# Transformer block with causal attention, convolutional cross-mixing and quantized gated feed-forward

A Trainium2 kernel in raw Bass, and a series of changes to it. Each change is traced through the code, then its result is given.

The kernel runs eight batches of 128 tokens through causal attention, a cross stage that convolves pairwise key products with a Toeplitz matrix, and a gated feed-forward whose weights are decoded from codes and scales. The five engines run hand-ordered instruction streams, and explicit counting semaphores order every exchange between them. The tensor engine multiplies 16-bit high and low parts into eight PSUM banks. The scalar engine evacuates banks and evaluates Exp and Gelu, while vector and gpsimd compute residual parts, statistics and products. SBUF regions and PSUM banks are reused as small rings, each guarded by a count that its last reader raises.

## The inputs

The reference program's inputs, by name, type and shape:

~~~text
x: float32 [8, 128, 256]
ctx_2048: float32 [8, 128, 256]
L0_attn_Wq: float32 [256, 256]
L0_attn_Wk: float32 [256, 256]
L0_attn_Wv: float32 [256, 256]
L0_attn_Wo: float32 [256, 256]
L0_xattn_ssm_kernel: float32 [16, 256]
L0_xattn_D: float32 [16]
L0_ffn_gate_W_packed: int32 [2048, 128]
L0_ffn_gate_scales: float32 [2048, 8]
L0_ffn_up_W_packed: int32 [2048, 128]
L0_ffn_up_scales: float32 [2048, 8]
L0_ffn_down_W_packed: int32 [256, 1024]
L0_ffn_down_scales: float32 [256, 64]
~~~

## The kernel

This version passes the check below. Parts that the changes do not touch are left out, as marked.

~~~python
from contextlib import ExitStack
import concourse.bass as bass
from concourse import mybir
F32, F16, BF16, I32 = mybir.dt.float32, mybir.dt.float16, mybir.dt.bfloat16, mybir.dt.int32
F8, U8 = mybir.dt.float8e4, mybir.dt.uint8
ACT = mybir.ActivationFunctionType
ALU = mybir.AluOpType
AX = mybir.AxisListType
P = 128
B = 8
D = 256
CHUNKS = D // P
H = 16
DH = D // H
HD = 8
NPAIR = 5
NSLOT = 8
DIAG = 11
YROW = 52
MLP = 2048
STEPS = MLP // D
UNITS = STEPS * 4
RW = 4
HALF = 512
EPS = 1e-5
SCALE = 1.0 / 128 ** 0.5
NEG = -1.0e30
W_GAIN = 16.0
MAX_GAIN = 8.0
DECODE_GAIN = 2.0 ** 6 * W_GAIN
UP_SCALE = 1.0 / W_GAIN
def build(nc, x_d, ctx_d, wqkv_d, wo_d, ker_d, skip_d, gu_scale_d, down_scale_d, codes_d, out_d):
    scr = nc.dram_tensor("qk_scratch", (2, 2, 2, DH, H, HALF), F16, kind="Internal").ap()
    kscr = nc.dram_tensor("kscr", (H, 384, 2), F16, kind="Internal").ap()
    ctx = ExitStack()
    with ctx:
        def sb(name, shape, dt=F32):
            return ctx.enter_context(nc.sbuf_tensor(name, shape, dt))
        def sem(name):
            return ctx.enter_context(nc.semaphore(name))
        def view(ap, dims, offset=0):
            return bass.AP(ap.tensor, ap.offset + offset, [list(ap.ap[0])] + [list(d) for d in dims])
        X = sb("X", [P, B, D])
        XN = sb("XN", [P, B, D])
# ... lines 45 to 53 left out
        KVR = 4
        KV = arena[:, 3072:5632].bitcast(F16).rearrange("p (r m s n) -> p r m s n", r=KVR, m=2, s=2)
        T = arena[:, 5632:9728].bitcast(F16).rearrange("p (h l s) -> p h l s", h=H, s=2)
        KPR = 2
# ... lines 58 to 60 left out
        Z = arena[:, 0:4096].rearrange("p (r n) -> p r n", r=2)
# ... lines 62 to 64 left out
        SOON = 2
        def codes(j):
            return (spare[:, 0:768] if j < SOON else arena[:, 5632 + 768 * (j % 2):6400 + 768 * (j % 2)]).bitcast(I32)
        def scales(j):
            return spare[:, 768:1536] if j < SOON else arena[:, 7168 + 768 * (j % 2):7936 + 768 * (j % 2)]
        def bits(j):
            return (xh32[:, 0:384] if j < SOON else arena[:, 8704:9088]).bitcast(I32)
        def bits2(j):
            return (xl32[:, 0:768] if j < SOON else arena[:, 4608:5376]).bitcast(I32)
# ... lines 74 to 79 left out
        QK = sb("QK", [P, 2, 2, H // 2, HALF], F16)
        late = QK[:, 0].rearrange("p a b c -> p (a b c)").bitcast(F32)
        VR = 4
        val = late[:, 0:2048].rearrange("p (r t) -> p r t", r=VR)
        IR = 4
# ... lines 85 to 87 left out
        PR = 4
        PT = sb("PT", [P, PR, 4, P])
# ... lines 90 to 99 left out
        oT = sb("oT", [P, 2, CHUNKS, P])
        qx = sb("qx", [P, 2, 2 * H, 16])
        R = sb("R", [P, 2, 2 * H, HD])
        stats = sb("stats", [P, B, 6])
        mv = sb("mv", [P, B, 2])
        veps = sb("veps", [P, B])
        shift = sb("shift", [P, B])
        rstd = sb("rstd", [P, B])
        nhalf = sb("nhalf", [P, B])
        mx = sb("mx", [P, 2, H])
        ms = sb("ms", [P, 2, H])
        mp = sb("mp", [P, 2, 2 * H], F16)
        mT = sb("mT", [2 * H, 2, P], F16)
        em = sb("em", [P, 4, H])
        ident = sb("ident", [P, P])
        identb = sb("identb", [P, P], BF16)
        identh = sb("identh", [P, P], F16)
        later = sb("later", [P, P])
        above = sb("above", [P, 65], BF16)
# ... lines 119 to 121 left out
        psum = ctx.enter_context(nc.psum_tensor("bank", [P, 8, 512], F32))
# ... lines 123 to 140 left out
        s_scr = [sem(f"s_scr{i}") for i in range(4)]
        s_pack = [[sem(f"s_pack{g}{k}") for k in range(2)] for g in range(2)]
        s_v, s_vs = sem("s_v"), sem("s_vs")
        s_tap = sem("s_tap")
        s_kscr = sem("s_kscr")
        s_kv = [sem("s_kv0"), sem("s_kv1")]
        s_kvh = sem("s_kvh")
        s_kvl = [sem("s_kvl0"), sem("s_kvl1")]
        s_y, s_ys = [sem(f"s_y{c}") for c in range(2)], [sem(f"s_ys{c}") for c in range(2)]
        s_s, s_max = sem("s_s"), sem("s_max")
        s_mch = sem("s_mch")
        s_em = sem("s_em")
        s_mpt = sem("s_mpt")
        s_mt = sem("s_mt")
        s_ms, s_mhi = sem("s_ms"), sem("s_mhi")
        s_rows = [sem(f"s_rows{r}") for r in range(2)]
        s_minus = sem("s_minus")
        s_stt = sem("s_stt")
        s_exp, s_pv = sem("s_exp"), sem("s_pv")
# ... lines 160 to 174 left out
        CONV_EARLY = 8
        EARLY = 4
        DECODE_AHEAD = 7
        WARM = (13, 2, 1)
        ORDER = ([(j, n, g) for g in range(2) for j in range(EARLY) for n in range(2)]
                 + [(j, n, g) for j in range(EARLY, STEPS) for n in range(2) for g in range(2)])
        last_of = {j: u for u, (j, _, _) in enumerate(ORDER)}
        def late_decode(u, at):
            j, rest = divmod(u - at + DECODE_AHEAD, 4)
            return [j] if rest == 0 and EARLY <= j < STEPS else []
        def lo_done(u):
            return (s_ilv, u + 1) if u < 2 * EARLY - 1 else (s_il, u - 2 * EARLY + 2)
        def conv_bank(h, lc):
            return bank[2 + (2 * h + lc) % 4] if h < CONV_EARLY else bank[6 + lc]
        def head_group(g):
            return g % 2, [4 * (g // 2) + j for j in range(4)]
        def load_codes(q, j):
            r = j % 2
            if j == 0:
                q.wait_ge(s_xt, 4)
            if j == SOON:
                for lc in range(2):
                    q.wait_ge(s_y[lc], H)
            before = j - 1 if j < SOON else j - 2
            if before >= 0:
                q.wait_ge(s_w32, 2 * (before + 1))
            q.dma_start(codes(j), codes_d[j]).then_inc(s_code[r], 16)
            q.dma_start(scales(j)[:, 0:512], bass.AP(
                gu_scale_d.tensor, gu_scale_d.offset + j * 8 * 512,
                [[512, 8], [0, 16], [1, 512]])).then_inc(s_code[r], 16)
            q.dma_start(scales(j)[:, 512:768], bass.AP(
                down_scale_d.tensor, down_scale_d.offset + j * 8 * D,
                [[D, 8], [0, 16], [1, D]])).then_inc(s_code[r], 16)
        @block.sync
        def _(sp):
            def load_x(pr, n):
                sp.dma_start(X[:, 2 * pr:2 * pr + 2 * n, :],
                             x_d[2 * pr:2 * pr + 2 * n].rearrange("b t d -> t b d")).then_inc(s_x[pr], 16)
            def load_w(w):
                sp.dma_start(wqkv32[:, :, w, :],
                             wqkv_d[w].rearrange("(c p) n -> p c n", p=P)).then_inc(s_w[w], 16)
            def load_ctx(m):
                sp.dma_start(kx[:, m], ctx_d[m]).then_inc(s_ctx[m], 16)
            def load_skip():
                sp.dma_start(taps[:, :], ker_d).then_inc(s_skip, 16)
                sp.dma_start(skip[:, :], bass.AP(skip_d.tensor, skip_d.offset,
                                                 [[1, H], [1, 1]])).then_inc(s_skip, 16)
            def store_taps():
                sp.wait_ge(s_tap, 3)
                sp.dma_start(kscr, taps16[:, :, :]).then_inc(s_kscr, 16)
            def load_toeplitz(g):
                sp.wait_ge(s_kscr, 16)
                sp.dma_start(T[:, 8 * g:8 * g + 8, :, :].rearrange("p h l s -> p h (l s)"),
                             bass.AP(kscr.tensor, kscr.offset + 2 + 8 * g * 768,
                                     [[2, P], [768, 8], [1, 2 * D]])).then_inc(s_toep[g], 16)
            def load_wo():
                sp.dma_start(wo[:, :, :], wo_d.rearrange("(c p) n -> p c n", p=P)).then_inc(s_w[3], 16)
            def fill_minus():
                sp.wait_ge(s_const, 2)
                for g in range(2):
                    for par in range(2):
                        sp.dma_start(QK[64 * par + 48:64 * par + 50, g, 1],
                                     view(minus, [[0, H // 2], [1, HALF]])).then_inc(s_minus, 16)
            def store_qk(g, k, m):
                sp.wait_ge(s_qkl, 4 * g + 2 * k + m + 1)
                for part in range(2):
                    sp.dma_start(scr[g, k, part, :, 8 * m:8 * m + 8],
                                 nat[g][k][:, m, part, :]).then_inc(s_scr[2 * g + k], 16)
            def pack_qk(g, k):
                sp.wait_ge(s_scr[2 * g + k], 64)
                for par in range(2):
                    for first, parts, row in ((0, 2, 0), (0, 1, 32)) if k == 0 else ((0, 1, 0), (0, 2, 16)):
# ... lines 247 to 250 left out
            def max_rows(b):
                sp.wait_ge(s_mt, b + 1)
                for par in range(2):
                    rows = 64 * par + 48
                    sp.dma_start(QK[rows:rows + 2, b // 4, 0, :, P * (b % 4):P * (b % 4) + P],
                                 mT[H * par:H * par + H, b % 2, :]).then_inc(s_rows[b % 2], 16)
            def early_codes(j):
                load_codes(sp, j)
# ... lines 259 to 289 left out
            max_rows(3)
            early_codes(2)
            max_rows(4)
            early_codes(3)
            max_rows(5)
            max_rows(6)
            max_rows(7)
            for j in range(EARLY, STEPS):
                load_codes(sp, j)
            for b, n in ((0, 2), (2, 2), (4, 2), (6, 1)):
                sp.wait_ge(s_fin, b + n)
                sp.dma_start(out_d[b:b + n].rearrange("b t d -> t b d"), XN[:, b:b + n, :]).then_inc(s_out, 16)
            sp.wait_ge(s_out, 16 * 5)
        @block.gpsimd
        def _(pool):
            g_ = nc.gpsimd
            z = [0]
            def own(ins):
                z[0] += 1
                ins.then_inc(s_zero, 1)
                pool.wait_ge(s_zero, z[0])
            own(g_.memset(ident[:, :], 0.0))
            g_.affine_select(out=ident[:, :], in_=ident[:, :], compare_op=ALU.not_equal, fill=1.0, base=0,
                             pattern=[[-1, P]], channel_multiplier=1).then_inc(s_const, 1)
            own(g_.memset(nhalf[:, :], -0.5))
            g_.memset(minus, -MAX_GAIN).then_inc(s_const, 1)
            def rstds(ln, n0, n):
                if ln == 0:
                    own(g_.tensor_scalar(veps[:, n0:n0 + n], mv[:, n0:n0 + n, 1], EPS, None, ALU.add))
                    g_.tensor_tensor(rstd[:, n0:n0 + n], veps[:, n0:n0 + n], nhalf[:, n0:n0 + n],
                                     ALU.pow).then_inc(s_rstd[ln], n)
                else:
                    own(g_.tensor_tensor(rstd[:, n0:n0 + n], veps[:, n0:n0 + n], nhalf[:, n0:n0 + n], ALU.pow))
                    g_.tensor_scalar(shift[:, n0:n0 + 1], mv[:, n0:n0 + 1, 0], rstd[:, n0:n0 + 1], -1.0,
                                     ALU.mult, ALU.mult).then_inc(s_rstd[ln], 1)
            def rstd_x(n0, n):
                pool.wait_ge(s_mv[0], n0 + n)
                rstds(0, n0, n)
            def make_ones():
                g_.memset(vaug[:, :, :, DH:DH + 1], 1.0).then_inc(s_const, 1)
            rstd_x(0, 2)
            make_ones()
# ... lines 332 to 343 left out
            def products(h):
                m = 1
                if h >= KPR:
                    pool.wait_ge(s_kvl[1], h - KPR + 1)
                a = kx[:, m, :, h, :]
                g_.tensor_tensor(
                    view(kvp[:, h % KPR, m, :], [[40, B], [8, NPAIR], [1, HD]]),
                    view(a, [[12 * H, B], [0, NPAIR], [1, HD]]),
                    view(a, [[12 * H, B], [1, NPAIR], [1, HD]]), ALU.mult).then_inc(s_kv[1], 1)
            def kv_lo(h):
                pool.wait_ge(s_kvh, h + 1)
                g_.tensor_tensor(KV[:, h % KVR, 1, 1, :], kvp[:, h % KPR, 1, :], KV[:, h % KVR, 1, 0, :],
                                 ALU.subtract).then_inc(s_kvl[1], 1)
            pool.wait_ge(s_ctx[1], 16)
            for h in range(KPR):
                products(h)
# ... lines 360 to 368 left out
            def max_pieces(b):
                r = b % 2
                pool.wait_ge(s_mhi, b + 1)
                hi = view(mp[:, r], [[16, 2], [4, 2], [1, 4]])
                lo = view(mp[:, r], [[16, 2], [4, 2], [1, 4]], 8)
                by_half = [[4, 2], [8, 2], [1, 4]]
                g_.tensor_tensor(lo, view(ms[:, r], by_half), hi, ALU.subtract).then_inc(s_mch, 1)
            def conv_products(b, lc):
                r = b % 2
                if lc == 0:
                    pool.wait_ge(s_qx, b + 1)
                    if b >= 2:
                        pool.wait_ge(s_r, 2 * (b - 1))
                if b == 0:
                    pool.wait_ge(s_ys[lc], 2 * H)
                rows, convolved, q = 1024 * lc, YROW * (B * lc + b), 16 * H * lc
                every = [2 * B * YROW, H]
                g_.tensor_tensor(view(Z[:, r], [[64, H], [1, NPAIR], [NSLOT, HD]], rows),
                                 view(Ys[:, 0, 0], [every, [DIAG, NPAIR], [1, HD]], convolved),
                                 view(qx[:, r], [[16, H], [1, NPAIR], [1, HD]], q), ALU.mult).then_inc(s_z, 1)
                g_.tensor_tensor(view(Z[:, r], [[64, H], [1, 3], [NSLOT, HD]], rows + NPAIR),
                                 view(Ys[:, 0, 0], [every, [DIAG - 1, 3], [1, HD]], convolved + DIAG - 1),
                                 view(qx[:, r], [[16, H], [-1, 3], [1, HD]], q + 7), ALU.mult).then_inc(s_z, 1)
            def decode_scale(j, nib):
                if nib == 0:
                    pool.wait_ge(s_bits, 5 * j + 5)
                    pool.wait_ge(s_code[j % 2], 48 * (j // 2 + 1))
                    if j == 0:
                        pool.wait_ge(s_v, B)
                    else:
                        pool.wait_ge(s_ffl, j)
                g_.tensor_tensor(W32[:, nib, :], bits(j)[:, 192 * nib:192 * nib + 192].bitcast(F8),
                                 scales(j), ALU.mult).then_inc(s_w32, 1)
            def act_lo(u):
                pool.wait_ge(s_ih, u + 1)
                if u >= IR:
                    pool.wait_ge(s_down, u - IR + 1)
                g_.tensor_tensor(il[:, u % IR], val[:, u % VR], ih[:, u % IR], ALU.subtract).then_inc(s_il, 1)
            def rstd_cross(b):
                pool.wait_ge(s_veps[1], b + 1)
                rstds(1, b, 1)
            def rstd_ffn(b):
                pool.wait_ge(s_veps[2], b + 1)
                rstds(2, b, 1)
            kv_lo(0)
# ... lines 414 to 496 left out
        def _(sc):
            s_ = nc.scalar
            def weight_hi(w):
                sc.wait_ge(s_w[w], 16)
                s_.activation(wqkvh[:, :, w, :], wqkv32[:, :, w, :], ACT.Copy).then_inc(s_wh, 1)
            def x_hi(pr):
                sc.wait_ge(s_xt, pr + 1)
                s_.activation(xTh[:, :, 256 * pr:256 * pr + 256].rearrange("p c (b t) -> p b c t", b=2),
                              bank[pr % 2][:, :].rearrange("p (b c t) -> p b c t", b=2, c=2),
                              ACT.Copy).then_inc(s_xth, 1)
            def q_hi(g, n):
                sc.wait_ge(s_qk, 4 * g + n + 1)
                s_.activation(nat[g][n // 2][:, n % 2, 0, :], bank[2 + n][:, :],
                              ACT.Copy).then_inc(s_qkh, 1)
            def v_out(b):
                sc.wait_ge(s_v, b + 1)
                s_.activation(vaug[:, b, :, 0:DH],
                              bank[6 + b % 2][:, 0:D].rearrange("p (h d) -> p h d", h=H),
                              ACT.Copy).then_inc(s_vs, 1)
            def kv_hi(h):
                for m in range(2):
                    sc.wait_ge(s_kv[m], h + 1)
                    if h >= KVR:
                        sc.wait_ge(s_y[m], h - KVR + 1)
                s_.activation(KV[:, h % KVR, :, 0, :], kvp[:, h % KPR, :, :], ACT.Copy).then_inc(s_kvh, 1)
            def conv_out(h, lc):
                sc.wait_ge(s_y[lc], h + 1)
                s_.activation(view(Ys[:, h, lc], [[YROW, B], [DIAG, NPAIR], [1, HD]]),
                              conv_bank(h, lc)[:, 0:320].rearrange("p (b d m) -> p b d m", b=B, d=NPAIR),
                              ACT.Copy).then_inc(s_ys[lc], 1)
                s_.activation(view(Ys[:, h, lc], [[YROW, B], [DIAG, 3], [1, 3]], HD),
                              view(conv_bank(h, lc)[:, 0:320], [[40, B], [HD, 3], [1, 3]], HD + 5),
                              ACT.Copy).then_inc(s_ys[lc], 1)
            def max_hi(b):
                sc.wait_ge(s_ms, b + 1)
                if b >= 2:
                    sc.wait_ge(s_mpt, b - 1)
                s_.activation(view(mp[:, b % 2], [[16, 2], [4, 2], [1, 4]]),
                              view(ms[:, b % 2], [[4, 2], [8, 2], [1, 4]]), ACT.Copy).then_inc(s_mhi, 1)
                exp_max(b)
            def exp_max(b):
                sc.wait_ge(s_ms, b + 1)
                if b >= 4:
                    sc.wait_ge(s_och, 4 * (b - 4) + 1)
                s_.activation(em[:, b % 4, :], ms[:, b % 2], ACT.Exp, scale=-SCALE * MAX_GAIN).then_inc(s_em, 1)
            def probs(b, p):
                n = 2 * b + p
                sc.wait_ge(s_stt, n + 1)
                if n >= 2:
                    sc.wait_ge(s_pv, 2 * (n - 1))
                s_.activation(PT[:, 2 * (n % 2):2 * (n % 2) + 2].rearrange("p g h t -> p g (h t)"), psum[:, 2:4, :],
                              ACT.Exp, scale=SCALE).then_inc(s_exp, 1)
            def pv_out(b):
                sc.wait_ge(s_pv, 4 * b + 4)
                if b >= 2:
                    sc.wait_ge(s_tok, b - 1)
                else:
                    sc.wait_ge(s_scr[3], 64)
                s_.activation(pvs[:, b % 2, :], bank[4 + b % 2][:, :], ACT.Copy).then_inc(s_pvs, 1)
            def w_hi_step(j):
                sc.wait_ge(s_w32, 2 * (j + 1))
                if j == 0:
                    for n in range(3):
                        sc.wait_ge(s_scr[n], 64)
                if j == 2:
                    sc.wait_ge(s_wl, 3)
                if j >= RW:
                    sc.wait_ge(s_down, last_of[j - RW] + 1)
                s_.activation(Wh[j % RW], W32[:, :, :], ACT.Copy, scale=DECODE_GAIN).then_inc(s_ffh, 1)
            def act_hi(u):
                sc.wait_ge(s_act, u + 1)
                if u >= IR:
                    sc.wait_ge(s_down, u - IR + 1)
                s_.activation(ih[:, u % IR], val[:, u % VR], ACT.Copy).then_inc(s_ih, 1)
            def gate_gelu(u):
                if u == 0:
                    sc.wait_ge(s_s, 2 * B)
                    sc.wait_ge(s_stt, 2 * B)
                sc.wait_ge(s_g, u + 1)
                if u >= VR:
                    sc.wait_ge(*lo_done(u - VR))
                s_.activation(val[:, u % VR], bank[2 * (u % 2)][:, :], ACT.Gelu_apprx_tanh,
                              scale=1.0 / W_GAIN).then_inc(s_gel, 1)
            def ln_apply(ln, b):
                sc.wait_ge(s_x1 if ln == 1 else s_x2, b + 1)
                sc.wait_ge(s_rstd[ln], b + 1)
                if ln == 1 and b == 0:
                    sc.wait_ge(s_w32, 2 * SOON)
                s_.activation(XN[:, b, :], X[:, b, :], ACT.Identity, bias=shift[:, b:b + 1],
                              scale=rstd[:, b:b + 1]).then_inc(s_xn[ln], 1)
            def take_heads(b):
                sc.wait_ge(s_ot, b + 1)
                if b >= 2:
                    sc.wait_ge(s_proj, b - 1)
                s_.activation(oT[:, b % 2], bank[7][:, 0:D].rearrange("p (c t) -> p c t", c=2),
                              ACT.Copy).then_inc(s_ott, 1)
            def take_out(b):
                sc.wait_ge(s_proj, b + 1)
                s_.activation(X[:, b, :], bank[7][:, 0:D], ACT.Copy).then_inc(s_x1, 1)
            def take_max(b):
                sc.wait_ge(s_mpt, b + 1)
                if b >= 2:
                    sc.wait_ge(s_rows[b % 2], 32 * (b // 2))
                s_.activation(mT[:, b % 2, :], bank[7][0:2 * H, 0:P],
                              ACT.Copy).then_inc(s_mt, 1)
            def take_query(b):
                sc.wait_ge(s_qt, b + 1)
                if b >= 2:
                    sc.wait_ge(s_z, 4 * (b - 2) + 4)
                s_.activation(view(qx[:, b % 2], [[16, 2 * H], [HD, 2], [1, HD]]),
                              view(bank[6][:, :], [[HD, 2 * H], [0, 2], [1, HD]]),
                              ACT.Copy).then_inc(s_qx, 1)
            def take_ffn(b):
                sc.wait_ge(s_yt, b + 1)
                s_.activation(xTh[:, :, P * b:P * b + P],
                              bank[7][:, 0:D].rearrange("p (c t) -> p c t", c=2),
                              ACT.Copy).then_inc(s_yth, 1)
            def decode_hi(j):
                w_hi_step(j)
# ... lines 616 to 643 left out
            kv_hi(5)
            conv_out(1, 1)
            conv_out(2, 0)
            kv_hi(6)
            v_out(5)
            conv_out(2, 1)
            kv_hi(7)
            conv_out(3, 0)
            conv_out(3, 1)
            conv_out(4, 0)
            kv_hi(8)
            conv_out(4, 1)
            v_out(6)
            conv_out(5, 0)
            v_out(7)
            conv_out(5, 1)
            kv_hi(9)
            conv_out(6, 0)
            conv_out(6, 1)
            conv_out(7, 0)
            kv_hi(10)
            conv_out(7, 1)
            max_hi(0)
            conv_out(8, 0)
            conv_out(8, 1)
            kv_hi(11)
            take_max(0)
            kv_hi(12)
            conv_out(9, 0)
            conv_out(9, 1)
            conv_out(10, 0)
            max_hi(1)
            conv_out(10, 1)
            conv_out(11, 0)
            conv_out(11, 1)
            kv_hi(13)
            take_max(1)
            probs(0, 0)
            conv_out(12, 0)
            conv_out(12, 1)
            probs(0, 1)
            max_hi(2)
            conv_out(13, 0)
            kv_hi(14)
            kv_hi(15)
            conv_out(13, 1)
            decode_hi(0)
            conv_out(14, 0)
            conv_out(14, 1)
            probs(1, 0)
            max_hi(3)
            conv_out(15, 0)
            conv_out(15, 1)
            probs(1, 1)
            take_max(2)
            pv_out(0)
            pv_out(1)
            max_hi(4)
            take_max(3)
            probs(2, 0)
            take_heads(0)
            probs(2, 1)
            decode_hi(1)
            take_out(0)
            max_hi(5)
            take_heads(1)
            pv_out(2)
            ln_apply(1, 0)
            probs(3, 0)
            take_query(0)
            take_out(1)
            probs(3, 1)
            take_max(4)
            pv_out(3)
            take_heads(2)
            take_out(2)
            probs(4, 0)
            ln_apply(1, 1)
            take_max(5)
            max_hi(6)
            take_query(1)
            probs(4, 1)
            take_heads(3)
            decode_hi(2)
            ln_apply(1, 2)
            max_hi(7)
            take_out(3)
            probs(5, 0)
            take_max(6)
            take_query(2)
            pv_out(4)
            ln_apply(2, 0)
            probs(5, 1)
            ln_apply(1, 3)
            take_max(7)
            probs(6, 0)
            pv_out(5)
            take_ffn(0)
            probs(6, 1)
            take_query(3)
            take_heads(4)
            probs(7, 0)
            ln_apply(2, 1)
            take_out(4)
            take_heads(5)
            pv_out(6)
            take_ffn(1)
            probs(7, 1)
            ln_apply(1, 4)
            take_out(5)
            ln_apply(2, 2)
            take_query(4)
            take_heads(6)
            pv_out(7)
            take_ffn(2)
            take_out(6)
            take_heads(7)
            ln_apply(2, 3)
            take_out(7)
            ln_apply(1, 5)
            take_ffn(3)
            take_query(5)
            gate_gelu(0)
            ln_apply(1, 6)
            gate_gelu(1)
            act_hi(0)
            decode_hi(3)
            act_hi(1)
            gate_gelu(2)
            ln_apply(1, 7)
            take_query(6)
            gate_gelu(3)
            ln_apply(2, 4)
            take_query(7)
            take_ffn(4)
            act_hi(2)
            act_hi(3)
            gate_gelu(4)
            gate_gelu(5)
            act_hi(4)
            gate_gelu(6)
            ln_apply(2, 5)
            act_hi(5)
            take_ffn(5)
            ln_apply(2, 6)
            take_ffn(6)
            ln_apply(2, 7)
            gate_gelu(7)
            take_ffn(7)
            act_hi(6)
            for u in range(2 * EARLY, UNITS):
                gate_gelu(u)
                act_hi(u - 1)
                for j in late_decode(u, 3):
                    w_hi_step(j)
            act_hi(UNITS - 1)
            sc.wait_ge(s_fin, B)
            sc.dma_start(out_d[B - 1], XN[:, B - 1, :]).then_inc(s_out, 16)
        @block.vector
        def _(ve):
            v_ = nc.vector
            def ln_stats(ln, b):
                v_.bn_stats(out=stats[:, b, :], in_=X[:, b, :]).then_inc(s_st[ln], 1)
                ve.wait_ge(s_st[ln], b + 1)
                v_.bn_aggr(out=mv[:, b, :], in_=stats[:, b, :]).then_inc(s_mv[ln], 1)
                if ln > 0:
                    ve.wait_ge(s_mv[ln], b + 1)
                    v_.tensor_scalar(veps[:, b:b + 1], mv[:, b, 1:2], EPS, None, ALU.add).then_inc(s_veps[ln], 1)
            def stats_x(b):
                if b in (0, 2, 4):
                    ve.wait_ge(s_x[b // 2], 16)
                ln_stats(0, b)
            def apply_x(b):
                ln_apply(0, b, 2 * (b // 2) + 2 if b < 4 else B)
            def ln_apply(ln, b, n):
                ve.wait_ge(s_rstd[ln], n)
                v_.tensor_scalar(XN[:, b, :], X[:, b, :], mv[:, b, 0:1], rstd[:, b:b + 1],
                                 ALU.subtract, ALU.mult).then_inc(s_xn[ln], 1)
            def x_lo(pr):
                ve.wait_ge(s_xth, pr + 1)
                v_.tensor_tensor(xTl[:, :, 256 * pr:256 * pr + 256].rearrange("p c (b t) -> p b c t", b=2),
                                 bank[pr % 2][:, :].rearrange("p (b c t) -> p b c t", b=2, c=2),
                                 xTh[:, :, 256 * pr:256 * pr + 256].rearrange("p c (b t) -> p b c t", b=2),
                                 ALU.subtract).then_inc(s_xtl, 1)
            def weight_lo(w):
                ve.wait_ge(s_wh, w + 1)
                v_.tensor_tensor(wqkvl[:, :, w, :], wqkv32[:, :, w, :], wqkvh[:, :, w, :],
                                 ALU.subtract).then_inc(s_wl, 1)
            def q_lo(g, n):
                ve.wait_ge(s_qkh, 4 * g + n + 1)
                v_.tensor_tensor(nat[g][n // 2][:, n % 2, 1, :], bank[2 + n][:, :],
                                 nat[g][n // 2][:, n % 2, 0, :], ALU.subtract).then_inc(s_qkl, 1)
            def products(h):
# ... lines 837 to 841 left out
                v_.tensor_tensor(view(kvp[:, h % KPR, 0, :], [[40, B], [8, NPAIR], [1, HD]]),
                                 view(a, [[12 * H, B], [0, NPAIR], [1, HD]]),
                                 view(a, [[12 * H, B], [1, NPAIR], [1, HD]]), ALU.mult).then_inc(s_kv[0], 1)
            def kv_lo(h):
                ve.wait_ge(s_kvh, h + 1)
                v_.tensor_tensor(KV[:, h % KVR, 0, 1, :], kvp[:, h % KPR, 0, :], KV[:, h % KVR, 0, 0, :],
                                 ALU.subtract).then_inc(s_kvl[0], 1)
            def split_taps():
                ve.wait_ge(s_skip, 32)
                v_.tensor_tensor(taps[:, 128:129], taps[:, 128:129], skip[:, :], ALU.add).then_inc(s_tap, 1)
                ve.wait_ge(s_tap, 1)
                v_.tensor_copy(out=taps16[:, :, 0], in_=taps[:, :]).then_inc(s_tap, 1)
                ve.wait_ge(s_tap, 2)
                v_.tensor_tensor(taps16[:, :, 1], taps[:, :], taps16[:, :, 0], ALU.subtract).then_inc(s_tap, 1)
# ... lines 856 to 871 left out
            def normalise(b):
# ... lines 873 to 879 left out
                v_.tensor_tensor(view(attended, [[32, H], [1, DH + 1]]), tail[:, :, :],
                                 view(attended, [[32, H], [1, DH + 1]]), ALU.add).then_inc(s_och, 1)
                ve.wait_ge(s_och, 4 * b + 2)
                v_.reciprocal(rec[:, :], view(attended, [[32, H]], DH)).then_inc(s_och, 1)
# ... lines 884 to 908 left out
            def w_lo(j):
                ve.wait_ge(s_ffh, j + 1)
                v_.scalar_tensor_tensor(out=Wl[j % RW].rearrange("p a b -> p (a b)"),
                                        in0=W32[:, :, :].rearrange("p a b -> p (a b)"), scalar=DECODE_GAIN,
                                        in1=Wh[j % RW].rearrange("p a b -> p (a b)"),
                                        op0=ALU.mult, op1=ALU.subtract).then_inc(s_ffl, 1)
# ... lines 915 to 921 left out
            def gate_up(u):
                ve.wait_ge(s_gel, u + 1)
                ve.wait_ge(s_u, u + 1)
                v_.scalar_tensor_tensor(out=val[:, u % VR], in0=bank[2 * (u % 2) + 1][:, :], scalar=UP_SCALE,
                                        in1=val[:, u % VR], op0=ALU.mult, op1=ALU.mult).then_inc(s_act, 1)
            def act_lo(u):
                ve.wait_ge(s_ih, u + 1)
                if u >= IR:
                    ve.wait_ge(s_down, u - IR + 1)
                v_.tensor_tensor(il[:, u % IR], val[:, u % VR], ih[:, u % IR], ALU.subtract).then_inc(s_ilv, 1)
            def stats_ffn(b):
                ve.wait_ge(s_rt, b + 1)
                v_.tensor_tensor(X[:, b, :], X[:, b, :], bank[6][:, 0:D], ALU.add).then_inc(s_x2, 1)
                ve.wait_ge(s_x2, b + 1)
                ln_stats(2, b)
            def stats_cross(b):
                ve.wait_ge(s_x1, b + 1)
                ln_stats(1, b)
            def ffn_lo(b):
                ve.wait_ge(s_yth, b + 1)
                v_.tensor_tensor(xTl[:, :, P * b:P * b + P],
                                 bank[7][:, 0:D].rearrange("p (c t) -> p c t", c=2),
                                 xTh[:, :, P * b:P * b + P], ALU.subtract).then_inc(s_ytl, 1)
            def decode_codes(j):
                codes_split(j)
                codes_join(j)
# ... lines 948 to 1109 left out
            for b in range(B):
                if b in (0, 4, 6):
                    ve.wait_ge(s_down, UNITS - 1 + b // 4 + b // 6)
                v_.scalar_tensor_tensor(out=XN[:, b, :], in0=bank[4 + b // 2][:, D * (b % 2):D * (b % 2) + D],
                                        scalar=1.0 / W_GAIN, in1=X[:, b, :],
                                        op0=ALU.mult, op1=ALU.add).then_inc(s_fin, 1)
        @block.tensor
        def _(pe):
            t_ = nc.tensor
            mmul = t_.matmul
            pe.wait_ge(s_const, 1)
            def keep_busy(n):
                for _ in range(n):
                    mmul(bank[7][:, 0:P], ident[:, :], ident[:, :], start=True, stop=True)
            def transpose_x(pr):
                if pr < 2:
                    keep_busy(WARM[pr])
                for b in (2 * pr, 2 * pr + 1):
                    pe.wait_ge(s_xn[0], b + 1)
                    if pr >= 2 and b % 2 == 0:
                        pe.wait_ge(s_xtl, pr - 1)
                    for c in range(2):
                        last = t_.transpose(bank[pr % 2][:, 256 * (b % 2) + P * c:256 * (b % 2) + P * c + P],
                                            XN[:, b, P * c:P * c + P], ident[:, :])
                last.then_inc(s_xt, 1)
            def three(out, ah, al, bh, bl, chunks):
                n = 0
# ... lines 1137 to 1141 left out
            def project_qk(n, t0, t1):
                k, m = n // 2, n % 2
                return three(bank[2 + n][:, t0 % HALF:t0 % HALF + t1 - t0],
                             lambda c: wqkvh[:, c, k, P * m:P * m + P], lambda c: wqkvl[:, c, k, P * m:P * m + P],
                             lambda c: xTh[:, c, t0:t1], lambda c: xTl[:, c, t0:t1], range(2))
# ... lines 1147 to 1156 left out
            def qk_half(n):
                pe.wait_ge(s_xtl, 4)
                pe.wait_ge(s_qkl, n + 1)
                project_qk(n, HALF, 2 * HALF).then_inc(s_qk, 1)
# ... lines 1161 to 1168 left out
                      lambda c: wqkvh[:, c, 2, :], lambda c: wqkvl[:, c, 2, :], range(2)).then_inc(s_v, 1)
            reader = {6: (s_vs, B), 7: (s_vs, B)}
            def take(n, last_reader, count):
                pe.wait_ge(*reader[n])
                reader[n] = (last_reader, count)
            def convolve(h, lc):
                if h == 0 and lc == 0:
                    pe.wait_ge(s_qkl, 8)
                if h >= CONV_EARLY:
                    take(6 + lc, s_ys[lc], 2 * h + 2)
                elif h >= 2:
                    pe.wait_ge(s_ys[lc], 2 * (h - 1))
                out = conv_bank(h, lc)[:, 0:320]
                if lc == 0:
                    if h % 8 == 0:
                        pe.wait_ge(s_toep[h // 8], 16)
                    pe.wait_ge(s_kvl[0], h + 1)
                    for n, (s, r) in enumerate(((0, 0), (1, 0), (0, 1))):
                        last = mmul(out, T[:, h, 0:P, s], KV[:, h % KVR, 0, r, :], start=(n == 0), stop=(n == 2))
                    last.then_inc(s_y[0], 1)
                else:
                    pe.wait_ge(s_kvl[0], h + 1)
                    for n, (s, r) in enumerate(((0, 0), (1, 0), (0, 1))):
                        mmul(out, T[:, h, P:2 * P, s], KV[:, h % KVR, 0, r, :], start=(n == 0), stop=False)
                    pe.wait_ge(s_kvl[1], h + 1)
                    for n, (s, r) in enumerate(((0, 0), (1, 0), (0, 1))):
                        last = mmul(out, T[:, h, 0:P, s], KV[:, h % KVR, 1, r, :], start=False, stop=(n == 2))
                    last.then_inc(s_y[1], 1)
            half = [slice(0, 64), slice(64, P)]
            def fill_masked(banks, transposed):
                dark, first = (half[1], 0) if transposed else (half[0], 64)
                for par in range(2):
                    rows = half[par]
                    mmul(view(banks[par][dark, :], [[P, 4], [1, 64]], first), identb[rows, rows],
                         view(above[rows, :], [[0, 4], [0, 64]], 64), start=True, stop=True, skip_group_check=True)
            def quadrants(banks, transposed, rows_used, b, p):
# ... lines 1205 to 1224 left out
            def scores(b, p):
                n = 2 * b + p
                if n == 0:
                    pe.wait_ge(s_xtl, 4)
                    pe.wait_ge(s_const, 4)
                    fill_masked(bank[0:2], False)
                else:
                    pe.wait_ge(s_max, n)
                quadrants(bank[0:2], False, 48, b, p).then_inc(s_s, 1)
            def scores_t(b, p):
                n = 2 * b + p
                if n == 0:
                    for lc in range(2):
                        pe.wait_ge(s_ys[lc], 2 * CONV_EARLY)
                    pe.wait_ge(s_minus, 64)
                    fill_masked(bank[2:4], True)
                else:
                    pe.wait_ge(s_exp, n)
                quadrants(bank[2:4], True, 50, b, p).then_inc(s_stt, 1)
            def attend(b, g):
                n = 4 * b + g
                pe.wait_ge(s_exp, n // 2 + 1)
                if g == 0:
# ... lines 1248 to 1252 left out
                for j in range(4):
                    last = mmul(bank[4 + b % 2][32 * j:32 * j + DH + 1, P * g:P * g + P], vaug[:, b, 4 * g + j, :],
                                PT[:, n % PR, j, :], start=True, stop=True)
                last.then_inc(s_pv, 1)
            def gate_and_up(u):
                j, nib, g = ORDER[u]
# ... lines 1259 to 1272 left out
            def down(u):
# ... lines 1274 to 1285 left out
                for tt in range(4):
# ... lines 1287 to 1294 left out
                    if tt == 3 or tt == 1 and u == UNITS - 1:
                        last.then_inc(s_down, 1)
            def row_scores(b, p):
                if p == 0 and b % 4 == 0:
                    for k in range(2):
                        pe.wait_ge(s_pack[b // 4][k], 64)
                scores(b, p)
            def key_scores(b, p):
                if p == 0:
                    pe.wait_ge(s_rows[b % 2], 32 * (b // 2 + 1))
                scores_t(b, p)
# ... lines 1306 to 1319 left out
            def turn_max(b):
                take(7, s_mt, b + 1)
                pe.wait_ge(s_mch, b + 1)
                mmul(bank[7][0:2 * H, 0:P], mp[:, b % 2, :], identh[:, :], start=True, stop=True).then_inc(s_mpt, 1)
            def turn_query(b):
                take(6, s_qx, b + 1)
                pe.wait_ge(s_xn[1], b + 1)
                for c in range(2):
                    last = t_.transpose(bank[6][:, P * c:P * c + P], XN[:, b, P * c:P * c + P], ident[:, :])
                last.then_inc(s_qt, 1)
# ... lines 1330 to 1347 left out
            def turn_ffn(b):
                take(7, s_ytl, b + 1)
                pe.wait_ge(s_xn[2], b + 1)
                for c in range(2):
                    last = t_.transpose(bank[7][:, P * c:P * c + P], XN[:, b, c::2], ident[:, :])
                last.then_inc(s_yt, 1)
# ... lines 1354 to 1548 left out
def kernel(x, ctx_2048, L0_attn_Wq, L0_attn_Wk, L0_attn_Wv, L0_attn_Wo, L0_xattn_ssm_kernel, L0_xattn_D,
# ... lines 1550 to 1554 left out
    def arr(a):
        return np.asarray(a)
    def regroup(a, axis):
        a = arr(a)
        a = np.moveaxis(a, axis, 0)
        a = a.reshape(2, 4, 2, DH, D).transpose(0, 2, 1, 3, 4).reshape(D, D)
        return np.moveaxis(a, 0, axis)
    keys = arr(ctx_2048).transpose(2, 0, 1).reshape(2, P, B, H, HD)[:, ::-1]
    keys = np.concatenate([keys, keys[..., :4]], axis=-1)
    def dims_first(a):
        return arr(a).reshape(D, 2, H // 2, DH).transpose(0, 1, 3, 2).reshape(D, D)
# ... lines 1566 to 1569 left out
    def by_step(rows):
        k = rows.shape[1]
        return rows.reshape(STEPS, P, 2, k).transpose(0, 3, 2, 1).reshape(STEPS, k, 2 * P)
# ... lines 1573 to 1581 left out
    for name, a in named:
        a = np.ascontiguousarray(a)
        arrays[f"in_{name}"] = a
        args.append(nc.dram_tensor(f"in_{name}", a.shape, mybir.dt.from_np(a.dtype), kind="ExternalInput").ap())
    out = nc.dram_tensor("out", (B, P, D), F32, kind="ExternalOutput").ap()
# ... lines 1587 to 1590 left out
~~~

## The check

Each version is built for the chip and then run in the instruction-level simulator with its race detector on. The run must end, and the outputs must be finite and agree with the reference within bounds. A version can fail by a data race (a PSUM bank conflict among them), a semaphore race, a deadlock, NaN or inf, wrong values, a read of memory that it has not written, or a refusal by the build. The simulator fills memory that was never written with NaN and refuses most reads of bytes that still belong to an earlier tile.

## Change 1, to the kernel above

This one passes the check and is taken as given; later changes start from it.

~~~diff
--- before.py
+++ after.py
@@ -106,6 +106,7 @@
         shift = sb("shift", [P, B])
         rstd = sb("rstd", [P, B])
         nhalf = sb("nhalf", [P, B])
+        eps = sb("eps", [P, 1])
         mx = sb("mx", [P, 2, H])
         ms = sb("ms", [P, 2, H])
         mp = sb("mp", [P, 2, 2 * H], F16)
@@ -296,10 +297,10 @@
             max_rows(7)
             for j in range(EARLY, STEPS):
                 load_codes(sp, j)
-            for b, n in ((0, 2), (2, 2), (4, 2), (6, 1)):
-                sp.wait_ge(s_fin, b + n)
-                sp.dma_start(out_d[b:b + n].rearrange("b t d -> t b d"), XN[:, b:b + n, :]).then_inc(s_out, 16)
-            sp.wait_ge(s_out, 16 * 5)
+            for b in range(0, B, 2):
+                sp.wait_ge(s_fin, b + 2)
+                sp.dma_start(out_d[b:b + 2].rearrange("b t d -> t b d"), XN[:, b:b + 2, :]).then_inc(s_out, 16)
+            sp.wait_ge(s_out, 16 * B // 2)
         @block.gpsimd
         def _(pool):
             g_ = nc.gpsimd
@@ -312,6 +313,7 @@
             g_.affine_select(out=ident[:, :], in_=ident[:, :], compare_op=ALU.not_equal, fill=1.0, base=0,
                              pattern=[[-1, P]], channel_multiplier=1).then_inc(s_const, 1)
             own(g_.memset(nhalf[:, :], -0.5))
+            own(g_.memset(eps[:, :], EPS))
             g_.memset(minus, -MAX_GAIN).then_inc(s_const, 1)
             def rstds(ln, n0, n):
                 if ln == 0:
@@ -577,6 +579,9 @@
                     sc.wait_ge(*lo_done(u - VR))
                 s_.activation(val[:, u % VR], bank[2 * (u % 2)][:, :], ACT.Gelu_apprx_tanh,
                               scale=1.0 / W_GAIN).then_inc(s_gel, 1)
+            def ln_eps(ln, b):
+                sc.wait_ge(s_mv[ln], b + 1)
+                s_.activation(veps[:, b:b + 1], mv[:, b, 1:2], ACT.Identity, bias=eps[:, 0:1]).then_inc(s_veps[ln], 1)
             def ln_apply(ln, b):
                 sc.wait_ge(s_x1 if ln == 1 else s_x2, b + 1)
                 sc.wait_ge(s_rstd[ln], b + 1)
@@ -707,6 +712,7 @@
             take_out(0)
             max_hi(5)
             take_heads(1)
+            ln_eps(1, 0)
             pv_out(2)
             ln_apply(1, 0)
             probs(3, 0)
@@ -714,12 +720,14 @@
             take_out(1)
             probs(3, 1)
             take_max(4)
+            ln_eps(1, 1)
             pv_out(3)
             take_heads(2)
             take_out(2)
             probs(4, 0)
             ln_apply(1, 1)
             take_max(5)
+            ln_eps(1, 2)
             max_hi(6)
             take_query(1)
             probs(4, 1)
@@ -730,8 +738,10 @@
             take_out(3)
             probs(5, 0)
             take_max(6)
+            ln_eps(2, 0)
             take_query(2)
             pv_out(4)
+            ln_eps(1, 3)
             ln_apply(2, 0)
             probs(5, 1)
             ln_apply(1, 3)
@@ -741,13 +751,16 @@
             take_ffn(0)
             probs(6, 1)
             take_query(3)
+            ln_eps(2, 1)
             take_heads(4)
             probs(7, 0)
             ln_apply(2, 1)
             take_out(4)
             take_heads(5)
+            ln_eps(1, 4)
             pv_out(6)
             take_ffn(1)
+            ln_eps(2, 2)
             probs(7, 1)
             ln_apply(1, 4)
             take_out(5)
@@ -757,22 +770,28 @@
             pv_out(7)
             take_ffn(2)
             take_out(6)
+            ln_eps(2, 3)
             take_heads(7)
+            ln_eps(1, 5)
             ln_apply(2, 3)
             take_out(7)
             ln_apply(1, 5)
             take_ffn(3)
             take_query(5)
+            ln_eps(1, 6)
             gate_gelu(0)
             ln_apply(1, 6)
+            ln_eps(2, 4)
             gate_gelu(1)
             act_hi(0)
+            ln_eps(1, 7)
             decode_hi(3)
             act_hi(1)
             gate_gelu(2)
             ln_apply(1, 7)
             take_query(6)
             gate_gelu(3)
+            ln_eps(2, 5)
             ln_apply(2, 4)
             take_query(7)
             take_ffn(4)
@@ -780,12 +799,14 @@
             act_hi(3)
             gate_gelu(4)
             gate_gelu(5)
+            ln_eps(2, 6)
             act_hi(4)
             gate_gelu(6)
             ln_apply(2, 5)
             act_hi(5)
             take_ffn(5)
             ln_apply(2, 6)
+            ln_eps(2, 7)
             take_ffn(6)
             ln_apply(2, 7)
             gate_gelu(7)
@@ -797,8 +818,6 @@
                 for j in late_decode(u, 3):
                     w_hi_step(j)
             act_hi(UNITS - 1)
-            sc.wait_ge(s_fin, B)
-            sc.dma_start(out_d[B - 1], XN[:, B - 1, :]).then_inc(s_out, 16)
         @block.vector
         def _(ve):
             v_ = nc.vector
@@ -806,9 +825,6 @@
                 v_.bn_stats(out=stats[:, b, :], in_=X[:, b, :]).then_inc(s_st[ln], 1)
                 ve.wait_ge(s_st[ln], b + 1)
                 v_.bn_aggr(out=mv[:, b, :], in_=stats[:, b, :]).then_inc(s_mv[ln], 1)
-                if ln > 0:
-                    ve.wait_ge(s_mv[ln], b + 1)
-                    v_.tensor_scalar(veps[:, b:b + 1], mv[:, b, 1:2], EPS, None, ALU.add).then_inc(s_veps[ln], 1)
             def stats_x(b):
                 if b in (0, 2, 4):
                     ve.wait_ge(s_x[b // 2], 16)
~~~

## Change 2, on top of change 1

~~~diff
--- before.py
+++ after.py
@@ -720,14 +720,12 @@
             take_out(1)
             probs(3, 1)
             take_max(4)
-            ln_eps(1, 1)
             pv_out(3)
             take_heads(2)
             take_out(2)
             probs(4, 0)
             ln_apply(1, 1)
             take_max(5)
-            ln_eps(1, 2)
             max_hi(6)
             take_query(1)
             probs(4, 1)
~~~

The change deletes the calls `ln_eps(1, 1)` and `ln_eps(1, 2)` from the scalar engine's sequence and leaves everything else as it was. Two things are to be checked: whether `s_veps[1]` reaches the count that `rstd_cross(1)` awaits before the scalar engine waits in `ln_apply(1, 1)`, and whether `veps[:, 1:3]` holds the cross-norm variances plus EPS when `rstds` reads it.

In the version it starts from, the activation in `ln_eps` carries `.then_inc(s_veps[ln], 1)`, and `rstd_cross(b)` begins with `pool.wait_ge(s_veps[1], b + 1)`. Ahead of `ln_apply(1, 1)` the scalar list now holds one such call for the cross norm, `ln_eps(1, 0)`, so `s_veps[1]` stands at 1. That releases `rstd_cross(0)`, and `rstd_cross(1)` needs 2. Each `rstds(1, b, 1)` raises `s_rstd[1]` by 1, so it also stays at 1, while `ln_apply(1, 1)` waits for 2. The next increment, in `ln_eps(1, 3)`, stands behind that wait in the scalar stream. Scalar waits for gpsimd, and gpsimd waits for a scalar instruction that cannot be reached.

Column 1 of `veps` was written through `rstd_x(0, 2)`, in the `ln == 0` branch of `rstds`, so it holds the first norm's variance plus EPS. That is a second fault, but the pool wait stands before the `ALU.pow` that would read it. `turn_query(1)` then waits for `s_xn[1]` at 2, and `max_rows(5)` for the later `take_max(5)`: the kernel deadlocks.

Verdict: it deadlocks.

Result: the version deadlocked.

~~~text
DeadlockException: Deadlock detected!
simulate(): machine quiescent with 24 timeline(s) still parked — deadlock:
  core 0 I-152: parked on SemWait { wait: SyncWait { sync_type: semaphore, id: 164, ant_name: Some("s_mt"), wait_mode: sem_ge_imm, wait_value: Some(6), wait_reg: None }, receive_overhead_ns: 0 }
  core 0 I-1551: parked on SemWait { wait: SyncWait { sync_type: semaphore, id: 183, ant_name: Some("s_z"), wait_mode: sem_ge_imm, wait_value: Some(4), wait_reg: None }, receive_overhead_ns: 7 }
  core 0 I-1553: parked on DeviceAcquire { device: Engine { engine: DVE, component: WAIT_STAGE }, role: OTHER, parts: DeviceParts { mask: 65535, mode: 0 } }
  core 0 I-1555: parked on DeviceAcquire { device: Engine { engine: DVE, component: WAIT_STAGE }, role: OTHER, parts: DeviceParts { mask: 65535, mode: 0 } }
[cut]
~~~

## Change 3, on top of change 1

~~~diff
--- before.py
+++ after.py
@@ -297,10 +297,10 @@
             max_rows(7)
             for j in range(EARLY, STEPS):
                 load_codes(sp, j)
-            for b in range(0, B, 2):
-                sp.wait_ge(s_fin, b + 2)
-                sp.dma_start(out_d[b:b + 2].rearrange("b t d -> t b d"), XN[:, b:b + 2, :]).then_inc(s_out, 16)
-            sp.wait_ge(s_out, 16 * B // 2)
+            for b, n in ((0, 2), (2, 2), (4, 2), (6, 1)):
+                sp.wait_ge(s_fin, b + n)
+                sp.dma_start(out_d[b:b + n].rearrange("b t d -> t b d"), XN[:, b:b + n, :]).then_inc(s_out, 16)
+            sp.wait_ge(s_out, 16 * 5)
         @block.gpsimd
         def _(pool):
             g_ = nc.gpsimd
@@ -818,6 +818,8 @@
                 for j in late_decode(u, 3):
                     w_hi_step(j)
             act_hi(UNITS - 1)
+            sc.wait_ge(s_fin, B)
+            sc.dma_start(out_d[B - 1], XN[:, B - 1, :]).then_inc(s_out, 16)
         @block.vector
         def _(ve):
             v_ = nc.vector
~~~

The change splits the output store again, with the sync engine storing batches 0 to 6 in four DMAs and the scalar engine storing the last batch. Two things are to be checked: whether `s_fin` at `B` guarantees that `XN[:, B - 1, :]` is complete when the scalar engine issues its DMA, and whether the five stores bring `s_out` to exactly the 80 that sync awaits.

The vector engine's last loop writes `XN[:, b, :]` for `b in range(B)`, and each write carries `.then_inc(s_fin, 1)`. These are eight increments, so `sc.wait_ge(s_fin, B)` passes only after the write of batch 7 has completed, and the DMA behind it reads a finished row. The wait and the DMA come after `act_hi(UNITS - 1)`, at the end of the scalar stream. No scalar activation is held behind them, so the wait withholds nothing that the vector loop needs.

On the sync engine the four stores wait for `s_fin` at 2, 4, 6 and 7 and carry batches 0–1, 2–3, 4–5 and 6. With `out_d[B - 1]` from the scalar engine, the eight batches are stored once each. Four stores add 64 to `s_out`, and the fifth adds 16, which makes the 80 of `sp.wait_ge(s_out, 16 * 5)`. The Trainium skill's DMA page says that only a transfer's full 16 means its data has landed. A total of 80 needs all five in full, so sharing the semaphore between two queues does no harm.

Verdict: it passes the check.

Result: the version passed the check.

## Change 4, on top of change 1

~~~diff
--- before.py
+++ after.py
@@ -14,6 +14,7 @@
 DH = D // H
 HD = 8
 NPAIR = 5
+NUNIQ = 36
 NSLOT = 8
 DIAG = 11
 YROW = 52
@@ -148,6 +149,7 @@
         s_kvh = sem("s_kvh")
         s_kvl = [sem("s_kvl0"), sem("s_kvl1")]
         s_y, s_ys = [sem(f"s_y{c}") for c in range(2)], [sem(f"s_ys{c}") for c in range(2)]
+        s_wrap = sem("s_wrap")
         s_s, s_max = sem("s_s"), sem("s_max")
         s_mch = sem("s_mch")
         s_em = sem("s_em")
@@ -382,7 +384,7 @@
                     if b >= 2:
                         pool.wait_ge(s_r, 2 * (b - 1))
                 if b == 0:
-                    pool.wait_ge(s_ys[lc], 2 * H)
+                    pool.wait_ge(s_wrap, 8)
                 rows, convolved, q = 1024 * lc, YROW * (B * lc + b), 16 * H * lc
                 every = [2 * B * YROW, H]
                 g_.tensor_tensor(view(Z[:, r], [[64, H], [1, NPAIR], [NSLOT, HD]], rows),
@@ -526,9 +528,15 @@
                 s_.activation(view(Ys[:, h, lc], [[YROW, B], [DIAG, NPAIR], [1, HD]]),
                               conv_bank(h, lc)[:, 0:320].rearrange("p (b d m) -> p b d m", b=B, d=NPAIR),
                               ACT.Copy).then_inc(s_ys[lc], 1)
-                s_.activation(view(Ys[:, h, lc], [[YROW, B], [DIAG, 3], [1, 3]], HD),
-                              view(conv_bank(h, lc)[:, 0:320], [[40, B], [HD, 3], [1, 3]], HD + 5),
-                              ACT.Copy).then_inc(s_ys[lc], 1)
+            def wrap_round(g):
+                for lc in range(2):
+                    sc.wait_ge(s_ys[lc], 4 * g + 4)
+                rows = Ys[:, 4 * g, 0]
+                every = [YROW, 4 * 2 * B]
+                s_.activation(view(rows, [every, [1, 4]], 4 * DIAG + 4), view(rows, [every, [1, 4]], 4 * DIAG),
+                              ACT.Copy).then_inc(s_wrap, 1)
+                s_.activation(view(rows, [every, [DIAG, 3], [1, 3]], HD),
+                              view(rows, [every, [DIAG, 3], [1, 3]], DIAG + 5), ACT.Copy).then_inc(s_wrap, 1)
             def max_hi(b):
                 sc.wait_ge(s_ms, b + 1)
                 if b >= 2:
@@ -655,6 +663,7 @@
             kv_hi(7)
             conv_out(3, 0)
             conv_out(3, 1)
+            wrap_round(0)
             conv_out(4, 0)
             kv_hi(8)
             conv_out(4, 1)
@@ -668,6 +677,7 @@
             conv_out(7, 0)
             kv_hi(10)
             conv_out(7, 1)
+            wrap_round(1)
             max_hi(0)
             conv_out(8, 0)
             conv_out(8, 1)
@@ -681,6 +691,7 @@
             conv_out(10, 1)
             conv_out(11, 0)
             conv_out(11, 1)
+            wrap_round(2)
             kv_hi(13)
             take_max(1)
             probs(0, 0)
@@ -699,6 +710,7 @@
             max_hi(3)
             conv_out(15, 0)
             conv_out(15, 1)
+            wrap_round(3)
             probs(1, 1)
             take_max(2)
             pv_out(0)
@@ -1135,8 +1147,8 @@
             mmul = t_.matmul
             pe.wait_ge(s_const, 1)
             def keep_busy(n):
-                for _ in range(n):
-                    mmul(bank[7][:, 0:P], ident[:, :], ident[:, :], start=True, stop=True)
+                for i in range(n):
+                    mmul(bank[6 + i % 2][:, 256:256 + P], ident[:, :], ident[:, :], start=True, stop=True)
             def transpose_x(pr):
                 if pr < 2:
                     keep_busy(WARM[pr])
@@ -1191,24 +1203,26 @@
                 if h == 0 and lc == 0:
                     pe.wait_ge(s_qkl, 8)
                 if h >= CONV_EARLY:
-                    take(6 + lc, s_ys[lc], 2 * h + 2)
+                    take(6 + lc, s_ys[lc], h + 1)
                 elif h >= 2:
-                    pe.wait_ge(s_ys[lc], 2 * (h - 1))
-                out = conv_bank(h, lc)[:, 0:320]
+                    pe.wait_ge(s_ys[lc], h - 1)
+                out = view(conv_bank(h, lc)[:, 0:320], [[40, B], [1, NUNIQ]])
+                def kv(m, r):
+                    return view(KV[:, h % KVR, m, r, :], [[40, B], [1, NUNIQ]])
                 if lc == 0:
                     if h % 8 == 0:
                         pe.wait_ge(s_toep[h // 8], 16)
                     pe.wait_ge(s_kvl[0], h + 1)
                     for n, (s, r) in enumerate(((0, 0), (1, 0), (0, 1))):
-                        last = mmul(out, T[:, h, 0:P, s], KV[:, h % KVR, 0, r, :], start=(n == 0), stop=(n == 2))
+                        last = mmul(out, T[:, h, 0:P, s], kv(0, r), start=(n == 0), stop=(n == 2))
                     last.then_inc(s_y[0], 1)
                 else:
                     pe.wait_ge(s_kvl[0], h + 1)
                     for n, (s, r) in enumerate(((0, 0), (1, 0), (0, 1))):
-                        mmul(out, T[:, h, P:2 * P, s], KV[:, h % KVR, 0, r, :], start=(n == 0), stop=False)
+                        mmul(out, T[:, h, P:2 * P, s], kv(0, r), start=(n == 0), stop=False)
                     pe.wait_ge(s_kvl[1], h + 1)
                     for n, (s, r) in enumerate(((0, 0), (1, 0), (0, 1))):
-                        last = mmul(out, T[:, h, 0:P, s], KV[:, h % KVR, 1, r, :], start=False, stop=(n == 2))
+                        last = mmul(out, T[:, h, 0:P, s], kv(1, r), start=False, stop=(n == 2))
                     last.then_inc(s_y[1], 1)
             half = [slice(0, 64), slice(64, P)]
             def fill_masked(banks, transposed):
@@ -1251,7 +1265,7 @@
                 n = 2 * b + p
                 if n == 0:
                     for lc in range(2):
-                        pe.wait_ge(s_ys[lc], 2 * CONV_EARLY)
+                        pe.wait_ge(s_ys[lc], CONV_EARLY)
                     pe.wait_ge(s_minus, 64)
                     fill_masked(bank[2:4], True)
                 else:
~~~

The change convolves 36 of 40 columns per batch, fills the repeated `Ys` entries in a new `wrap_round`, halves the `s_ys` counts and moves the `keep_busy` output. Two things are to be checked: whether every PSUM column that `conv_out` reads has been written before, and whether every `Ys` entry that `conv_products` reads holds its final value once `s_wrap` reaches 8.

`conv_out` reads `conv_bank(h, lc)[:, 0:320]`, while the matmuls write columns 0 to 35 of each 40. Heads 0 to 7 use banks 2 to 5; `qk_half` writes all 512 columns of `bank[2 + n]`, and `pe.wait_ge(s_qkl, 8)` precedes the first convolution. Later heads use banks 6 and 7: `keep_busy(13)` fills columns 256 to 383 of both, and the value projections fill `0:D`. By the Trainium skill's PSUM page `first_mm` clears bits, not data, so the skipped columns hold old finite numbers.

They land at offsets 48–51 of each `Ys` row. `wrap_round` overwrites them from 44–47, equal because keys extended by `keys[..., :4]` make pair 4 symmetric. It fills 8–10, 19–21 and 30–32 from 16–18, 27–29 and 38–40, the columns copied before.

Each round covers 64 rows and waits for `s_ys[lc]` at `4 * g + 4`, raised by `conv_out` calls earlier in the scalar list. Four rounds of two increments make 8. With one `s_ys` increment per head, `h - 1`, `h + 1` and `CONV_EARLY` name the same evacuations.

Verdict: it passes the check.

Result: the version passed the check.
